# A change to a kernel

A Trainium2 kernel in raw Bass. Each change is traced through the code before it is run; then its result is given, and at the end why.

## The inputs

The reference program's inputs, by name, type and shape:

~~~text
L0_attn_x: float32 [16, 512, 128]
L0_attn_wave_w: float32 [16, 128]
L0_attn_wave_b: float32 [16]
L0_attn_kernel_w: float32 [512, 128]
L0_attn_kernel_b: float32 [512]
L0_attn_out_w: float32 [128, 128]
L0_ffn_w12: float32 [8, 512, 128]
L0_ffn_w3: float32 [8, 128, 256]
L0_ffn_gate_w: float32 [8, 128]
L0_c: float32 [16, 128]
L0_wmod: float32 [128, 768]
~~~

## The kernel

This version passes the check below. Parts that the changes do not touch are left out, as marked.

~~~python
import concourse.bass as bass
from concourse import mybir
from contextlib import ExitStack
B, L, C = 16, 512, 128
HEADS, D, TAPS, BINS = 8, 16, 32, 64
P = 128
RES = 8
HP = 64
PAIRS = B // 2
NJ = L // P
TILES = RES * HEADS
NR = PAIRS * RES
NT = PAIRS * TILES
# ... lines 14 to 16 left out
EDGES = BINS - 1
KALL = HEADS * PADK
ROWS = 32
# ... lines 20 to 23 left out
SCALE = 2.0 ** 27
GATE = 2.0 ** 90
EXPERTS, FF = 8, 256
HALVES = FF // P
TOP = 2
ASSIGNED = TOP * B * L
# ... lines 30 to 35 stand in the diff
EPS = 1e-5
MAX_FREQ, MIN_FREQ = 16.0, 1.0
def unit_order():
    order = [("ht", 0, 0), ("ht", 0, 1)] + [("ptt", 0, n) for n in range(4)] + [("count", 0), ("dl", 0, 0), ("dl", 0, 1)]
    for T in range(NT):
# ... lines 41 to 48 left out
        if h >= 6 and r == 3 and i:
            order.append(("h2", i - 1, h - 6))
        if h >= 6 and i + 1 < PAIRS:
            order += {2: [("ht", i + 1, h - 6)], 4: [("ptt", i + 1, h - 6)], 5: [("ptt", i + 1, h - 4)], 6: [("dl", i + 1, h - 6)]}.get(r, [])
    return order + [("h2", PAIRS - 1, 0), ("h2", PAIRS - 1, 1)]
def side_order():
    order = [("wave", 0), ("bins", 0), ("bins", 1)]
    for T in range(NT):
# ... lines 57 to 85 left out
def build(nc, x, wave_wT, wave_b, kern_wT, kern_b, out_wT, w12T, w3T, gateT, cT, wmod,
# ... lines 87 to 89 left out
    def rows(ap, extra):
        return bass.AP(ap.tensor, ap.offset, [list(ap.ap[0])] + [list(e) for e in extra])
# ... lines 92 to 100 left out
    slots = nc.dram_tensor("slot_scratch", [EXPERTS * CAP + SPARE * P, ROW], fp32, kind="Internal")
    yscr = nc.dram_tensor("y_scratch", [ASSIGNED + (EXPERTS + SPARE) * P, C], fp32, kind="Internal")
    ctx = ExitStack()
    with ctx:
        def sb(name, shape, dt=fp32):
            return ctx.enter_context(nc.sbuf_tensor(name, shape, dt))
# ... lines 107 to 113 left out
        tokpos = sb("tokpos", [P, RES + 1])
        ident = sb("ident", [P, P])
        identb = sb("identb", [P, P], bf16)
        iota = sb("iota", [P, EXPERTS])
# ... lines 118 to 128 left out
        mb = sb("mb", [P, 6, C])
        mb1 = sb("mb1", [P, 2, C])
        stats = sb("stats", [P, 2, RES, 6])
        mv = sb("mv", [P, 2, RES, 2])
        var = sb("var", [P, 2, RES])
        rstd = sb("rstd", [P, 2, RES])
# ... lines 135 to 163 left out
        hrow = sb("hrow", [P, TOP, RES, ROW])
        xo = sb("xo", [P, RES, C])
# ... lines 166 to 177 left out
        idrow = sb("idrow", [P, TOP, RES])
        trash = sb("trash", [P, EXPERTS + SPARE])
        tiles = sb("tiles", [P, SLOT_TILES + 1])
        rk = sb("rk", [P, RES + 1, EXPERTS])
        first = sb("first", [P, EXPERTS])
# ... lines 183 to 185 left out
        spots = sb("spots", [P, TOP, RES])
        spotu = sb("spotu", [P, TOP * RES], u32)
        padu = sb("padu", [P, EXPERTS], u32)
        fill = sb("fill", [P, EXPERTS])
        filli = sb("filli", [P, EXPERTS], i32)
        fillt = sb("fillt", [P, EXPERTS], i32)
        ntile = sb("ntile", [P, EXPERTS])
        upto = sb("upto", [P, 2, EXPERTS])
        hop = sb("hop", [P, EXPERTS])
# ... lines 195 to 200 stand in the diff
        flat = kn[:, :, :, :].rearrange("p s h k -> p (s h k)")
        wm = flat[:, 0:6 * C]
        stage = att[:, :, :].rearrange("p a n -> p (a n)")
        stages = [stage[:, 0:1024], stage[:, 1024:1536], stage[:, 1536:1536 + QUAD * EDGES]]
        zeros = flat[:, QUAD * 512:QUAD * 512 + KALL]
        w12 = flat[:, 0:EXPERTS * 2 * FF]
        w3 = hgr[:, PAIRS % 2, :]
        xt = dl[:, :, :, :, :].rearrange("p s j h k -> p (s j h k)")[:, 0:XRING * ROW].rearrange("p (s n) -> p s n", s=XRING)
        zrow = att[:, :, :].rearrange("p a n -> p (a n)")[:, 0:EXPERTS * ROW].rearrange("p (e n) -> p e n", n=ROW)
        xT = ee[:, 0, 0:2 * P].rearrange("p (s n) -> p s n", s=2)
        sh = ee[:, 1, :].rearrange("p (s n) -> p s n", s=2)
        hid = aw[:, 0, 0:512].rearrange("p (s n) -> p s n", s=2)
        hidT = aw[:, 1, 0:512].rearrange("p (s n) -> p s n", s=2)
        yrow = aw[:, 2, 0:YRING * P].rearrange("p (s n) -> p s n", s=YRING)
        idu = sb("idu", [P, XRING], u32)
        y1 = att[:, 0:4, :].rearrange("p a n -> p (a n)").rearrange("p (s n) -> p s n", s=2)
        y2 = att[:, 4:8, :].rearrange("p a n -> p (a n)").rearrange("p (s n) -> p s n", s=2)
        xm = [xc[:, 0, :], xc[:, 1, :], xc[:, 2, :]] + [ht[:, n, :, :].rearrange("p r t -> p (r t)") for n in range(2)]
        xm += [t[:, :, :].rearrange("p r c -> p (r c)") for t in (hx, h2t, xo)]
        gbm = yt[:, 0:RES // 2, :].rearrange("p r n -> p (r n)").rearrange("p (f c) -> p f c", c=C)
# ... lines 221 to 227 stand in the diff
        s_stage = [sem(f"stage_loaded{n}") for n in range(3)]
        s_in, s_late, s_kw = sem("modulation_inputs_loaded"), sem("late_consts_loaded"), sem("k_weights_scaled")
        s_fm, s_mp = sem("first_modulation_ready"), sem("first_modulation_on_rows")
        s_xl, s_rs1, s_rs2, s_h = sem("x_loaded"), sem("first_deviation"), sem("second_deviation"), sem("h_ready")
        s_c1, s_c2 = sem("first_centred"), sem("second_centred")
        s_in1, s_in2 = sem("first_inverse_ready"), sem("second_inverse_ready")
# ... lines 234 to 245 left out
        s_ga, s_ow, s_xo, s_gc, s_sc = sem("gains_loaded"), sem("out_weights_scaled"), sem("x_new"), sem("h2_ready"), sem("scores_read")
        s_oh, s_gd, s_tg, s_gate = (sem("choice_masks"), sem("score_gap"), sem("gap_tanh"),
                                           sem("gates_in_rows"))
        s_sd = sem("side_product")
        s_kept, s_m1, s_ch, s_pch = sem("pair_kept"), sem("first_modulation_loaded"), sem("dve_step"), sem("pool_step")
        s_rk, s_hk, s_slot, s_scat = sem("ranks_read"), sem("rows_ready"), sem("spots_ready"), sem("rows_scattered")
        s_w, s_spare, s_pad2, s_tab = sem("expert_weights_loaded"), sem("spare_filled"), sem("pad_spots_ready"), sem("tile_table_ready")
        s_pads = [sem(f"pads_scattered{e}") for e in range(EXPERTS)]
        s_zrow = sem("zero_rows_ready")
        s_xt = [sem(f"slots_loaded{n}") for n in range(XRING)]
        s_xp, s_xe, s_hp, s_si, s_hid = sem("slots_turned"), sem("slots_evicted"), sem("hidden_product"), sem("silu_ready"), sem("hidden_ready")
        s_up, s_ue, s_zp, s_ze, s_idu = sem("hidden_turned"), sem("hidden_evicted"), sem("expert_product"), sem("expert_rows"), sem("targets_ready")
# ... lines 258 to 274 left out
        def _(sp):
# ... lines 276 to 296 left out
            for n in range(SPARE):
                sp.dma_start(slots[EXPERTS * CAP + n * P:EXPERTS * CAP + n * P + P, :], hrow[:, 0, n, :]).then_inc(s_spare, 16)
# ... lines 299 to 315 left out
            def modulation_in(i):
# ... lines 317 to 319 left out
                for b in range(2):
                    sp.dma_start(mb[HP * b:HP * b + HP, :, :].rearrange("p a c -> p (a c)"), row[b]).then_inc(s_modld, 16)
            def gains_in(i):
                if i:
                    sp.wait_ge(s_ow, i)
                for b in range(2):
                    sp.dma_start(gab[:, b, :], bass.AP(modscr, (2 * i + b) * 6 * C + 2 * C, [[0, P], [1, C]])).then_inc(s_ga, 16)
# ... lines 327 to 356 left out
            def kept_out(i):
                sp.wait_ge(s_xo, 2 * i + 2)
                sp.dma_start(xscr[i, :, :], xo[:, :, :].rearrange("p r c -> p (r c)")).then_inc(s_kept, 16)
# ... lines 360 to 369 left out
            for i in range(PAIRS):
                for r in range(RES):
# ... lines 372 to 376 left out
                    if r == 1 and i:
                        kept_out(i - 1)
# ... lines 379 to 391 left out
                        bins_in(R + 2)
            sp.wait_ge(s_kf, NR)
            sp.wait_ge(s_kd, NR)
# ... lines 395 to 407 stand in the diff
                at = spots_of[j % 4]
                if j >= XRING:
                    sp.wait_ge(s_ze, j - XRING + 1)
                    sp.wait_ge(s_idu, j - XRING + 1)
                sp.dma_start(xt[:, s, :], slots[bass.ds(at, P), :]).then_inc(s_xt[s], 16)
# ... lines 413 to 418 left out
            def fetch(f, s):
                for k, dst in enumerate((y1, y2)):
                    o = (k * PAIRS + f) * RES * P
                    sp.dma_start(dst[:, s, :], yscr[o:o + RES * P, :].rearrange("(p r) c -> p (r c)", r=RES)).then_inc(s_xf[s], 16)
            def store(f):
                sp.wait_ge(s_o, f + 1)
# ... lines 425 to 432 stand in the diff
            for n in range(YRING):
                sp.wait_ge(s_ys[n], 16 * len(range(n, SLOT_TILES, YRING)))
            fetch(0, 0)
# ... lines 436 to 443 left out
        def _(pool):
# ... lines 445 to 453 left out
            def step(ins):
                steps_done[0] += 1
                ins.then_inc(s_pch, 1)
                pool.wait_ge(s_pch, steps_done[0])
            def polished(which, i):
                pool.wait_ge(s_rs1 if which == 0 else s_rs2, i + 1)
# ... lines 460 to 466 left out
                pool.tensor_scalar(shift[:, which, :], t, -1.0, None, ALU.mult).then_inc(s_in1 if which == 0 else s_in2, 1)
# ... lines 468 to 472 left out
            def first_norm(i, half):
                pool.wait_ge(s_c1, RES * (i - 1) + RES // 2 * (half + 1))
# ... lines 475 to 478 left out
            def second_norm(i, half):
                pool.wait_ge(s_c2, RES * i + RES // 2 * (half + 1))
                last = modulated(hrow[:, 0, :, 0:C], mb[:, 4, :], mb[:, 3, :], half)
                if half:
                    last.then_inc(s_gc, 1)
            def out_weights(i):
# ... lines 485 to 487 left out
                pool.tensor_tensor(owg[:, :, :].rearrange("p (b g) c -> p b g c", b=2), ow[:, :, :].rearrange("p (b g) c -> p b g c", b=2),
                                   rows(gab[:, 0, :], [[C, 2], [0, HALF], [1, C]]), ALU.mult).then_inc(s_ow, 1)
            def rows_kept(i):
                pool.wait_ge(s_gc, i + 1)
                pool.tensor_copy(hrow[:, 1, :, 0:C], hrow[:, 0, :, 0:C])
                pool.tensor_scalar(hrow[:, :, :, C], idrow[:, :, :], float(i * RES * P), None, ALU.add).then_inc(s_hk, 1)
            def gates(i):
                pool.wait_ge(s_tg, i + 1)
                pool.tensor_scalar(hrow[:, 0, :, C + 1], tg[:, :], 0.5, 0.5, ALU.mult, ALU.add)
                pool.tensor_scalar(hrow[:, 1, :, C + 1], tg[:, :], -0.5, 0.5, ALU.mult, ALU.add).then_inc(s_gate, 1)
            def scattered(i, r, pace):
                pool.wait_ge(s_aw, pace)
                if r == 0:
                    pool.wait_ge(s_slot, i + 1)
                    pool.wait_ge(s_hk, i + 1)
                    pool.wait_ge(s_gate, i + 1)
                for k in range(TOP):
                    pool.indirect_dma_start(out=slots[:, :], out_offset=bass.IndirectOffsetOnAxis(ap=spotu[:, k * RES + r:k * RES + r + 1], axis=0),
                                            in_=hrow[:, k, r, :], in_offset=None).then_inc(s_scat, 16)
# ... lines 507 to 538 left out
            def edge_terms(R):
# ... lines 540 to 544 left out
                pool.tensor_tensor(kr[:, R % 2, :], kr[:, R % 2, :], kd[:, R % 2, :], ALU.mult).then_inc(s_kr, 1)
            def ends(R):
                k = kn[:, R % KRING, :, :]
                pool.wait_ge(s_eld[R % 2], 16 * (R // 2 + 1))
                pool.tensor_scalar(ka[:, R % 2, :, 0], k[:, :, LO], TAPS * SCALE, None, ALU.mult).then_inc(s_kf, 1)
# ... lines 550 to 554 left out
            pool.tensor_copy(identb[:, :], ident[:, :]).then_inc(s_set, 1)
# ... lines 556 to 561 left out
            pool.tensor_copy(hrow[:, 0, 0:SPARE, C], trash[:, EXPERTS:EXPERTS + SPARE]).then_inc(s_zrow, 1)
# ... lines 563 to 569 left out
            for i in range(PAIRS):
                last, more = i - 1, i + 1 < PAIRS
                for r in range(RES):
# ... lines 573 to 595 left out
                    if r == 0:
                        if more:
                            polished(0, i + 1)
                        if i >= 2:
                            scattered(i - 2, 6, R * HEADS + 6)
                    if r == 1 and i:
                        polished(1, last)
                    if r == 1 and more:
# ... lines 604 to 607 left out
                    if r == 3:
                        if more:
                            params(i + 1)
                        if i:
                            rows_kept(last)
                    if r == 5 and i:
                        scattered(last, 0, R * HEADS + 5)
                    if r == 6 and i:
                        scattered(last, 2, R * HEADS + 5)
                    if r == 7 and i:
# ... lines 618 to 638 stand in the diff
                pool.indirect_dma_start(out=yscr[:, :], out_offset=bass.IndirectOffsetOnAxis(ap=idu[:, s:s + 1], axis=0),
                                        in_=yrow[:, y, :], in_offset=None).then_inc(s_ys[y], 16)
        @block.scalar
        def _(act):
# ... lines 643 to 645 left out
            for n in range(2):
                act.activation(mod[:, n * 384:n * 384 + 384], ps[n][0:B, 0:384], ACT.Copy).then_inc(s_silu, 1)
            act.wait_ge(s_stage[0], 16)
            act.activation(cn[:, :, :].rearrange("p q n -> p (q n)"), stages[0], ACT.Copy).then_inc(s_cast, 1)
            def h_turned(i, n):
                act.wait_ge(s_at, UNIT["ht", i, n] + 1)
                act.activation(ht[:, i % 2, 4 * n:4 * n + 4, :].rearrange("p r t -> p (r t)"), ps_t[UNIT["ht", i, n] % 2][:, :], ACT.Copy).then_inc(s_ev, 1)
            def centred(which, i, r):
                if r == 0:
                    act.wait_ge(s_in2 if which else s_in1, i + 1)
                    if which and i:
                        act.wait_ge(s_scat, 16 * TOP * RES * i)
                    elif which:
# ... lines 659 to 662 left out
                src = xo[:, r, :] if which else xc[:, i % 3, r * C:r * C + C].rearrange("p (h d) -> p h d", d=D)
                dst = hrow[:, 0, r, 0:C] if which else by_head(hx[:, r, :])
                act.activation(dst, src, ACT.Identity, bias=shift[:, which, r:r + 1], scale=rstd[:, which, r:r + 1]).then_inc(s_c2 if which else s_c1, 1)
            def waves(i):
                act.wait_ge(s_wv, i + 1)
                act.activation(freq[:, :, :], rows(wv[:, 0, 0:1], [[2, TILES]]), ACT.Tanh, scale=0.5)
                act.activation(rows(x3[:, 0, 2:3], [[3, TILES]]), rows(wv[:, 0, 1:2], [[2, TILES]]), ACT.Tanh).then_inc(s_tanh, 1)
            def params_turned(i, n):
                act.wait_ge(s_at, UNIT["ptt", i, n] + 1)
                act.activation(ptt[:, i % 2, 4 * n:4 * n + 4, :].rearrange("p r t -> p (r t)"), ps_t[UNIT["ptt", i, n] % 2][:, :], ACT.Copy).then_inc(s_ev, 1)
            def steps_turned(i, b):
                act.wait_ge(s_at, UNIT["dl", i, b] + 1)
                act.activation(dl[:, i % 2, :, :, D * b:D * b + D], ps_t[UNIT["dl", i, b] % 2][:, :].rearrange("p (j d h) -> p j h d", h=HEADS, d=D),
                               ACT.Copy).then_inc(s_ev, 1)
            def h2_turned(i, n):
                act.wait_ge(s_at, UNIT["h2", i, n] + 1)
                act.activation(h2t[:, 4 * n:4 * n + 4, :].rearrange("p r t -> p (r t)"), ps_t[UNIT["h2", i, n] % 2][:, :], ACT.Copy).then_inc(s_ev, 1)
            def gap_tanh(i):
                act.wait_ge(s_gd, i + 1)
                if i:
                    act.wait_ge(s_gate, i)
                act.activation(tg[:, :], gd[:, :], ACT.Tanh, scale=0.5).then_inc(s_tg, 1)
            def counted(R):
                act.wait_ge(s_at, UNIT["count", R] + 1)
                if R >= 2:
                    act.wait_ge(s_kr, R - 1)
                act.activation(en[:, R % 2, :], ps_t[UNIT["count", R] % 2][:, 0:HEADS * EDGES], ACT.Identity, scale=SCALE).then_inc(s_ev, 1)
            def gap(T):
# ... lines 691 to 694 left out
                act.activation(ps_s[T % BANKS][:, :], ps_s[T % BANKS][:, :], ACT.Relu, scale=f27[:, i % 2, r, h:h + 1]).then_inc(s_e, 1)
            def tile_evicted(T):
# ... lines 697 to 700 left out
                act.activation(att[:, h, :], ps_t[UNIT["tile", T] % 2][:, :], ACT.Copy).then_inc(s_ev, 1)
            def edge_evicted(R, g):
# ... lines 703 to 705 left out
                act.activation(att[:, HEADS + g, :], ps_t[UNIT["edge", R, g] % 2][:, :], ACT.Copy).then_inc(s_ev, 1)
            def copied(R):
# ... lines 708 to 711 left out
                act.activation(yt[:, r, :], ps_y[:, 0:HALF * P], ACT.Copy).then_inc(s_yy, 1)
# ... lines 713 to 722 left out
            for T in range(NT):
                i, R, r, h = T // TILES, T // HEADS, T // HEADS % RES, T % HEADS
                last, more = i - 1, i + 1 < PAIRS
# ... lines 726 to 729 left out
                if h == 1 and R + 1 < NR:
                    counted(R + 1)
# ... lines 732 to 737 left out
                if i:
                    if 1 <= h + RES * (r - 2) <= RES:
                        centred(1, last, h + RES * (r - 2) - 1)
                    if r == 3 and h >= 6:
                        h2_turned(last, h - 6)
                    if (r, h) == (4, 5):
                        gap_tanh(last)
                if more:
# ... lines 746 to 751 left out
                    if r == 4 and h >= 6:
                        params_turned(i + 1, h - 6)
                    if r == 5 and h >= 6:
                        params_turned(i + 1, h - 4)
# ... lines 756 to 764 stand in the diff
                    act.wait_ge(s_hid, j - 1)
                act.activation(sh[:, j % 2, :], ps_h[j % 2][:, 0:FF], ACT.Silu).then_inc(s_si, 1)
            def hidden_out(j):
# ... lines 768 to 780 stand in the diff
                    silu(j + 1)
# ... lines 782 to 787 stand in the diff
            pe.wait_ge(s_silu, 1)
            for n in range(2):
                nc.tensor.matmul(ps[n][0:B, 0:384], cs[:, :], wm[:, n * 384:n * 384 + 384], start=True, stop=True).then_inc(s_modps, 1)
            pe.wait_ge(s_fm, 1)
            for b in range(2):
                last = nc.tensor.matmul(side[HP * b:HP * b + HP, 0:2 * C], rows(ident[0:B, b:b + 1], [[0, HP]]), mod[:, 0:2 * C], start=True, stop=True)
# ... lines 794 to 805 left out
            def aside(*tag):
# ... lines 807 to 809 left out
                if u:
# ... lines 811 to 813 left out
                    elif old[0] == "rank":
                        pe.wait_ge(s_rk, old[1] + 1)
                    elif old[0] == "out":
                        pe.wait_ge(s_xo, 2 * old[1] + old[2] + 1)
                    elif old[0] == "gate":
                        pe.wait_ge(s_sc, old[1] + 1)
# ... lines 820 to 829 left out
            def h2_turned(i, n):
                if n == 0:
                    pe.wait_ge(s_gc, i + 1)
                bank = unit("h2", i, n)
                for r in range(4):
                    last = nc.tensor.transpose(bank[:, r * P:r * P + P], hrow[:, 0, 4 * n + r, 0:C], ident[:, :])
                last.then_inc(s_at, 1)
# ... lines 837 to 933 left out
            def scores(i):
                pe.wait_ge(s_ev, EVICTION["h2", i, 1])
                if i == 0:
                    pe.wait_ge(s_late, NLATE)
                bank = aside("gate", i)
                for r in range(RES):
                    last = nc.tensor.matmul(bank[:, r * 8:r * 8 + 8], h2t[:, r, :], gw[:, :], start=True, stop=True)
                last.then_inc(s_sd, 1)
            def ranks(i):
                pe.wait_ge(s_oh, i + 1)
                bank = aside("rank", i)
                nc.tensor.matmul(bank[:, 0:(RES + 1) * EXPERTS], tri[:, 0, :], both[:, :, :].rearrange("p r e -> p (r e)"), start=True, stop=False)
                for r in range(RES):
                    n = RES - r
                    last = nc.tensor.matmul(bank[:, (r + 1) * EXPERTS:(RES + 1) * EXPERTS], tri[:, 1, :],
                                            rows(both[:, r, 0:1], [[0, n], [1, EXPERTS]]), start=False, stop=(r == RES - 1))
                last.then_inc(s_sd, 1)
# ... lines 951 to 966 left out
            for T in range(NT):
                i, R, r, h = T // TILES, T // HEADS, T // HEADS % RES, T % HEADS
                last, more = i - 1, i + 1 < PAIRS
# ... lines 970 to 992 left out
                if i:
                    if (r, h) == (0, 7):
                        outputs(last, 1)
                    if r == 3 and h >= 6:
                        h2_turned(last, h - 6)
                    if (r, h) == (4, 1):
                        scores(last)
                    if (r, h) == (5, 1):
                        ranks(last)
                if more:
# ... lines 1003 to 1010 left out
                    if r == 6 and h >= 6:
                        steps_turned(i + 1, h - 6)
                if (r, h) == (6, 1):
# ... lines 1014 to 1028 stand in the diff
                    pe.wait_ge(s_hid, j - 1)
# ... lines 1030 to 1053 stand in the diff
                                                                                min_val=0, max_val=EXPERTS - 1)[1]
                if j + 2 < SLOT_TILES:
                    slots_turned(j + 2)
                if 0 <= j + 1 < SLOT_TILES:
                    hidden(j + 1)
                if 0 <= j < SLOT_TILES:
                    hidden_turned(j)
                if 0 <= j - 1 < SLOT_TILES:
                    second(j - 1)
        @block.vector
        def _(dve):
            n = [0]
            base = [0]
            def link(ins):
                n[0] += 1
                ins.then_inc(s_ch, 1)
                dve.wait_ge(s_ch, base[0] + n[0])
            def fence():
                nc.vector.memset(cell[:, :], 0.0)
            def spread(which, src, n):
                for r in range(4 * n, 4 * n + 4):
                    ins = nc.vector.bn_stats(stats[:, which, r, :], src[:, r * C:r * C + C])
                link(ins)
            def deviation(which, done):
                fence()
                for r in range(RES):
                    ins = nc.vector.bn_aggr(mv[:, which, r, :], stats[:, which, r, :])
                link(ins)
                nc.vector.tensor_tensor(var[:, which, :], rows(mv[:, which, 0, 1:2], [[2, RES]]), tiny[:, :], ALU.add).then_inc(done, 1)
# ... lines 1083 to 1096 left out
            nc.vector.tensor_scalar(mod[:, C:2 * C], mod[:, C:2 * C], 1.0, None, ALU.add).then_inc(s_fm, 1)
            dve.wait_ge(s_in1, 1)
            for r in range(RES):
                ins = nc.vector.tensor_scalar(by_head(hx[:, r, :]), xc[:, 0, r * C:r * C + C].rearrange("p (h d) -> p h d", d=D), mv[:, 0, r, 0:1], rstd[:, 0, r:r + 1], ALU.subtract, ALU.mult)
# ... lines 1101 to 1103 left out
            nc.vector.tensor_tensor(hx[:, :, :], hx[:, :, :], rows(side[:, 0:1], [[0, RES], [1, C]]), ALU.add).then_inc(s_h, 1)
            dve.wait_ge(s_silu, 3)
            link(nc.vector.tensor_scalar(mod[:, 4 * C:5 * C], mod[:, 4 * C:5 * C], 1.0, None, ALU.add))
            for a in (2, 5):
# ... lines 1108 to 1112 left out
                nc.vector.tensor_tensor(g, msign[:, :], mabs[:, :], ALU.mult).then_inc(s_mod, 1)
# ... lines 1114 to 1116 left out
            nc.vector.tensor_scalar(kbias[:, :], kbias[:, :], 1 / SCALE, None, ALU.mult).then_inc(s_kw, 1)
            dve.wait_ge(s_late, NLATE)
            link(nc.vector.tensor_scalar(first[:, :], iota[:, :], float(CAP), None, ALU.mult))
            def ranks_read(i):
                dve.wait_ge(s_sd, SIDE["rank", i] + 1)
                link(nc.vector.tensor_copy(rk[:, :, :].rearrange("p r e -> p (r e)"), side[:, 0:(RES + 1) * EXPERTS]))
                nc.vector.memset(cell[:, :], 0.0).then_inc(s_rk, 1)
            def spotted(i, part):
                if part == 0:
                    link(nc.vector.tensor_tensor(spot[:, :, :], rk[:, 0:RES, :], rows(first[:, :], [[0, RES], [1, EXPERTS]]), ALU.add))
                    nc.vector.tensor_tensor(first[:, :], first[:, :], rk[:, RES, :], ALU.add)
                    nc.vector.tensor_tensor(spot1[:, :, :], oh1[:, :, :], spot[:, :, :], ALU.mult)
                    link(nc.vector.tensor_tensor(spot2[:, :, :], oh2[:, :, :], spot[:, :, :], ALU.mult))
                else:
                    nc.vector.reduce_sum(spots[:, 0, :], spot1[:, :, :], AX.X)
                    link(nc.vector.reduce_sum(spots[:, 1, :], spot2[:, :, :], AX.X))
                    if i:
                        dve.wait_ge(s_scat, 16 * TOP * RES * i)
                    nc.vector.tensor_copy(spotu[:, :], spots[:, :, :].rearrange("p k r -> p (k r)")).then_inc(s_slot, 1)
            def waves(i):
                dve.wait_ge(s_sd, SIDE["wave", i] + 1)
                nc.vector.tensor_tensor(wv[:, :, :], side[:, 0:RES * 16].rearrange("p (r w) -> p r w", w=16),
                                        rows(wbias[:, :], [[0, RES], [1, 2 * HEADS]]), ALU.add).then_inc(s_wv, 1)
            def periods(i):
                dve.wait_ge(s_tanh, i + 1)
                half = (MAX_FREQ - MIN_FREQ) / 2
                f = freq[:, :, :].rearrange("p r h -> p (r h)")
                link(nc.vector.scalar_tensor_tensor(f, f, half, middle[:, :], ALU.mult, ALU.add))
                nc.vector.reciprocal(rows(x3[:, 0, 0:1], [[3, TILES]]), f).then_inc(s_fa, 1)
            def binned(R):
# ... lines 1147 to 1151 left out
                nc.vector.tensor_tensor(kn[:, R % KRING, :, LO:LO + BINS], side[:, :].rearrange("p (h k) -> p h k", k=BINS),
                                        kbias[:, :].rearrange("p (h k) -> p h k", k=BINS), ALU.add).then_inc(s_kn, 1)
            def weighted(T):
# ... lines 1155 to 1163 left out
                for a, b, o in ((0, r, 0), (r, RES, 1)):
                    if a < b:
                        ins = nc.vector.scalar_tensor_tensor(dst[:, a:b, :], src[:, a:b, :], -TAPS * SCALE,
                                                             rows(ks[:, R % 2, h, o:o + 1], [[0, b - a], [1, HP]]), ALU.max, ALU.mult)
                ins.then_inc(s_aw, 1)
# ... lines 1169 to 1174 left out
            def new_x(i, n):
                dve.wait_ge(s_sd, SIDE["out", i, n] + 1)
                if i:
                    dve.wait_ge(s_kept, 16 * i)
                nc.vector.tensor_tensor(xo[:, 4 * n:4 * n + 4, :].rearrange("p r c -> p (r c)"), side[:, :],
                                        xc[:, i % 3, 4 * n * C:4 * n * C + 4 * C], ALU.add).then_inc(s_xo, 1)
            def scores(i):
                dve.wait_ge(s_sd, SIDE["gate", i] + 1)
                link(nc.vector.tensor_copy(sc[:, :, :], side[:, 0:RES * 8].rearrange("p (r e) -> p r e", e=8)))
                nc.vector.memset(cell[:, :], 0.0).then_inc(s_sc, 1)
                for r in range(RES):
                    ins = nc.vector.max(top[:, r, :], sc[:, r, :])
                link(ins)
            def choices(i):
                fence()
                for r in range(RES):
                    ins = nc.vector.max_index(topi[:, r, :], top[:, r, :], sc[:, r, :])
                link(ins)
                if i:
                    dve.wait_ge(s_tg, i)
                nc.vector.tensor_tensor(gd[:, :], rows(top[:, 0, 0:1], [[8, RES]]), rows(top[:, 0, 1:2], [[8, RES]]), ALU.subtract).then_inc(s_gd, 1)
            def masks(i):
                link(nc.vector.tensor_copy(topf[:, :, :], topi[:, :, :]))
                it = rows(iota[:, :], [[0, RES], [1, EXPERTS]])
# ... lines 1199 to 1204 stand in the diff
            binned(1)
            for T in range(2):
                weighted(T)
            for T in range(NT):
                i, R, r, h = T // TILES, T // HEADS, T // HEADS % RES, T % HEADS
                last, more = i - 1, i + 1 < PAIRS
                if T + 2 < NT:
# ... lines 1212 to 1216 left out
                if more:
# ... lines 1218 to 1227 left out
                if i:
# ... lines 1229 to 1234 left out
                    if (r, h) == (4, 2):
                        scores(last)
                    if (r, h) == (4, 4):
                        choices(last)
                    if (r, h) == (4, 5):
                        masks(last)
                    if (r, h) == (5, 2):
                        ranks_read(last)
                    if (r, h) == (5, 3):
# ... lines 1244 to 1249 stand in the diff
                    second_spread(i, 0)
            i = PAIRS - 1
# ... lines 1252 to 1300 stand in the diff
                    dve.wait_ge(s_up, j - 1)
                nc.vector.tensor_tensor(hid[:, j % 2, :], sh[:, j % 2, :], ps_h[j % 2][:, FF:2 * FF], ALU.mult).then_inc(s_hid, 1)
            def targets(j):
                s = j % XRING
                dve.wait_ge(s_xt[s], 16 * (j // XRING + 1))
                if j >= XRING:
                    dve.wait_ge(s_ys[j % YRING], 16 * ((j - XRING) // YRING + 1))
                nc.vector.tensor_copy(idu[:, s:s + 1], xt[:, s, C:C + 1]).then_inc(s_idu, 1)
# ... lines 1309 to 1311 left out
            for j in range(SLOT_TILES):
                if j + 2 < SLOT_TILES:
                    slots_out(j + 2)
# ... lines 1315 to 1320 stand in the diff
                dve.wait_ge(s_xf[s], 32 * (f // 2 + 1))
                if f >= 2:
                    dve.wait_ge(s_out[s], 16 * (f // 2))
                link(nc.vector.tensor_tensor(xf[:, s, :], y1[:, s, :], y2[:, s, :], ALU.add))
                link(nc.vector.tensor_tensor(xf[:, s, :].rearrange("p (r c) -> p r c", c=C), xf[:, s, :].rearrange("p (r c) -> p r c", c=C),
                                             rows(gbm[:, f, :], [[0, RES], [1, C]]), ALU.mult))
                nc.vector.tensor_tensor(xf[:, s, :], xf[:, s, :], xm[f], ALU.add).then_inc(s_o, 1)
def kernel(**inputs):
# ... lines 1329 to 1342 left out
    ends = np.zeros((ROWS, EDGES))
# ... lines 1344 to 1390 left out
    data, args = {}, []
# ... lines 1392 to 1399 left out
~~~

## The check

Each version is built for the chip and then run in the instruction-level simulator with its race detector on. The run must end, and the outputs must be finite and agree with the reference within bounds. A version can fail by a data race, a semaphore race, a deadlock, NaN or inf, wrong values, a read of memory that it has not written, or a refusal by the build. The simulator fills memory that was never written with NaN and refuses most reads of bytes that still belong to an earlier tile. The race detector takes semaphore waits and drains, with what follows from them, as order. Queue order serves between TensorE's matmuls and transposes, except in the row-tile case below; on another engine it does not order a compute instruction's write after an earlier compute instruction's read, whatever the distance. It also counts as data races, when nothing orders them, two engines on one PSUM bank and 32-partition quadrant, reads included; two matmuls from different row tiles of one tiling mode into one bank and quadrant; and two Pool instructions in which different Q7 cores both read or both write the same 16 partitions, the cores being counted from each operand's start partition. A wait on an engine's compute instruction covers its earlier compute instructions. Most reads of SBUF or PSUM bytes last written under another tensor's name are refused, padding included.

## Change 1, to the kernel above

~~~diff
--- before.py
+++ after.py
@@ -30,6 +30,7 @@
 CAP = B * L + P
 SLOT_TILES = ASSIGNED // P + EXPERTS - 1
 SPARE = EXPERTS - 1
+EARLY = 104
 ROW = C + 2
 XRING = 12
 YRING = 4
@@ -195,6 +196,8 @@
         past = sb("past", [P, SLOT_TILES + 1])
         which = sb("which", [P, SLOT_TILES + 1])
         where = sb("where", [P, SLOT_TILES + 1])
+        early = sb("early", [P, EXPERTS + 1])
+        taken = sb("taken", [P, EXPERTS + 1])
         whichi = sb("whichi", [P, SLOT_TILES + 1], i32)
         wherei = sb("wherei", [P, SLOT_TILES + 1], i32)
         cell = sb("cell", [P, 1])
@@ -221,7 +224,7 @@
         xf = ka[:, :, :, :].rearrange("p s h k -> p s (h k)")
         ps = [pb(f"ps{n}") for n in range(8)]
         ps_s, ps_t, ps_y, side = ps[0:BANKS], ps[4:6], ps[6], ps[7]
-        ps_x, ps_h, ps_u, ps_z = ps[0:2], ps[2:4], ps[4:6], ps[6:8]
+        ps_x, ps_u, ps_h, ps_z = ps[0], ps[1], ps[2:4], ps[6]
         s_const, s_mod, s_modst, s_modld = sem("consts_loaded"), sem("mod_done"), sem("mod_stored"), sem("mod_loaded")
         s_silu, s_modps, s_zero = sem("silu_done"), sem("mod_product"), sem("edges_zeroed")
         s_cast, s_set = sem("const_cast"), sem("setup_done")
@@ -395,13 +398,9 @@
             sp.dma_start(w12, w12T).then_inc(s_w, 16)
             sp.wait_ge(s_y, 2 * HALF * NR)
             sp.dma_start(w3.rearrange("p (k c) -> p k c", c=C), w3T.rearrange("k p c -> p k c")).then_inc(s_w, 16)
-            kept_out(PAIRS - 1)
-            sp.wait_ge(s_kept, 16 * PAIRS)
             spots_of = [None] * 4
             def slots_in(j):
                 s = j % XRING
-                if j < EXPERTS:
-                    sp.wait_ge(s_pads[j], 16)
                 if j % 4 == 0:
                     spots_of[:] = nc.values_load_multi_w_load_instructions(wherei[0:1, j:j + 4], engines=(mybir.EngineType.SP,),
                                                                            min_val=0, max_val=EXPERTS * CAP + (SPARE - 1) * P)[1]
@@ -425,8 +424,18 @@
                 sp.dma_start(oflat[f, :, :], xf[:, f % 2, :]).then_inc(s_out[f % 2], 16)
             sp.wait_ge(s_tab, 1)
             sp.wait_ge(s_spare, 16 * SPARE)
-            sp.wait_ge(s_scat, 16 * TOP * RES * PAIRS)
+            sp.wait_ge(s_scat, 16 * TOP * RES * (PAIRS - 1))
             for j in range(SLOT_TILES):
+                if j == XRING:
+                    kept_out(PAIRS - 1)
+                if j == 2 * XRING:
+                    sp.wait_ge(s_kept, 16 * PAIRS)
+                    sp.wait_ge(s_sc, PAIRS)
+                if j == EARLY:
+                    sp.wait_ge(s_tab, 2)
+                    sp.wait_ge(s_scat, 16 * TOP * RES * PAIRS)
+                    for e in range(EXPERTS):
+                        sp.wait_ge(s_pads[e], 16)
                 slots_in(j)
                 if j >= 2 * XRING and j - 2 * XRING < PAIRS:
                     kept_in(j - 2 * XRING)
@@ -618,21 +627,34 @@
                         scattered(last, 4, R * HEADS + 5)
             i = PAIRS - 1
             for r in range(5, RES):
-                scattered(i - 1, r, NT)
+                scattered(i - 1, r, NT - 2 * (RES - r))
             polished(1, i)
             pool.wait_ge(s_yy, NR)
             pool.memset(zrow[:, :, 0:C], 0.0)
             pool.memset(zrow[:, :, C + 1:ROW], 0.0)
             step(pool.tensor_copy(zrow[:, :, C], trash[:, 0:EXPERTS]))
-            rows_kept(i)
-            gates(i)
-            for r in range(RES):
-                scattered(i, r, NT)
-            pool.wait_ge(s_pad2, 1)
-            for e in range(EXPERTS):
+            def last_scattered(n):
+                r, k = n // TOP, n % TOP
+                if n == 0:
+                    pool.wait_ge(s_slot, i + 1)
+                    pool.wait_ge(s_hk, i + 1)
+                    pool.wait_ge(s_gate, i + 1)
+                pool.indirect_dma_start(out=slots[:, :], out_offset=bass.IndirectOffsetOnAxis(ap=spotu[:, k * RES + r:k * RES + r + 1], axis=0),
+                                        in_=hrow[:, k, r, :], in_offset=None).then_inc(s_scat, 16)
+            def pads_out(e):
+                if e == 0:
+                    pool.wait_ge(s_pad2, 1)
                 pool.indirect_dma_start(out=slots[:, :], out_offset=bass.IndirectOffsetOnAxis(ap=padu[:, e:e + 1], axis=0),
                                         in_=zrow[:, e, :], in_offset=None).then_inc(s_pads[e], 16)
             for j in range(SLOT_TILES):
+                if j == 5:
+                    rows_kept(i)
+                if j == 12:
+                    gates(i)
+                if 17 <= j < 17 + TOP * RES:
+                    last_scattered(j - 17)
+                if 33 <= j < 33 + EXPERTS:
+                    pads_out(j - 33)
                 s, y = j % XRING, j % YRING
                 pool.wait_ge(s_ze, j + 1)
                 pool.wait_ge(s_idu, j + 1)
@@ -756,9 +778,6 @@
                     if r == 6 and h >= 6:
                         steps_turned(i + 1, h - 6)
             copied(NR - 1)
-            for n in range(2):
-                h2_turned(PAIRS - 1, n)
-            gap_tanh(PAIRS - 1)
             def silu(j):
                 act.wait_ge(s_hp, j + 1)
                 if j >= 2:
@@ -768,13 +787,13 @@
                 act.wait_ge(s_up, j + 1)
                 if j >= 2:
                     act.wait_ge(s_zp, j - 1)
-                act.activation(hidT[:, j % 2, :], ps_u[j % 2][:, 0:FF], ACT.Copy).then_inc(s_ue, 1)
+                act.activation(hidT[:, j % 2, :], ps_u[:, 0:FF], ACT.Copy).then_inc(s_ue, 1)
             def rows_out(j):
                 s, y = j % XRING, j % YRING
                 act.wait_ge(s_zp, j + 1)
                 if j >= YRING:
                     act.wait_ge(s_ys[y], 16 * (j // YRING))
-                act.activation(yrow[:, y, :], ps_z[j % 2][:, 0:C], ACT.Identity, scale=xt[:, s, C + 1:C + 2]).then_inc(s_ze, 1)
+                act.activation(yrow[:, y, :], ps_z[:, 0:C], ACT.Identity, scale=xt[:, s, C + 1:C + 2]).then_inc(s_ze, 1)
             silu(0)
             for j in range(SLOT_TILES):
                 if j + 1 < SLOT_TILES:
@@ -782,6 +801,10 @@
                 hidden_out(j)
                 if j:
                     rows_out(j - 1)
+                if j in (6, 7):
+                    h2_turned(PAIRS - 1, j - 6)
+                if j == 11:
+                    gap_tanh(PAIRS - 1)
             rows_out(SLOT_TILES - 1)
         @block.tensor
         def _(pe):
@@ -1014,15 +1037,11 @@
                     outputs(i, 0)
             weigh(NR - 1, 1)
             outputs(PAIRS - 1, 1)
-            for n in range(2):
-                h2_turned(PAIRS - 1, n)
-            scores(PAIRS - 1)
-            ranks(PAIRS - 1)
             def slots_turned(j):
                 pe.wait_ge(s_xt[j % XRING], 16 * (j // XRING + 1))
-                if j >= 2:
-                    pe.wait_ge(s_xe, j - 1)
-                nc.tensor.transpose(ps_x[j % 2][:, 0:P], xt[:, j % XRING, 0:C], ident[:, :]).then_inc(s_xp, 1)
+                if j >= 1:
+                    pe.wait_ge(s_xe, j)
+                nc.tensor.transpose(ps_x[:, 0:P], xt[:, j % XRING, 0:C], ident[:, :]).then_inc(s_xp, 1)
             def hidden(j):
                 pe.wait_ge(s_xe, j + 1)
                 if j >= 2:
@@ -1030,24 +1049,31 @@
                 nc.tensor.matmul(ps_h[j % 2][:, :], xT[:, j % 2, :], w12[:, bass.ds(experts[j % 8] * (2 * FF), 2 * FF)], start=True, stop=True).then_inc(s_hp, 1)
             def hidden_turned(j):
                 pe.wait_ge(s_hid, j + 1)
-                if j >= 2:
-                    pe.wait_ge(s_ue, j - 1)
+                if j >= 1:
+                    pe.wait_ge(s_ue, j)
                 for k in range(HALVES):
-                    last = nc.tensor.transpose(ps_u[j % 2][:, k * P:k * P + P], hid[:, j % 2, k * P:k * P + P], ident[:, :])
+                    last = nc.tensor.transpose(ps_u[:, k * P:k * P + P], hid[:, j % 2, k * P:k * P + P], ident[:, :])
                 last.then_inc(s_up, 1)
             def second(j):
                 pe.wait_ge(s_ue, j + 1)
-                if j >= 2:
-                    pe.wait_ge(s_ze, j - 1)
+                if j >= 1:
+                    pe.wait_ge(s_ze, j)
                 for k in range(HALVES):
-                    last = nc.tensor.matmul(ps_z[j % 2][:, 0:C], hidT[:, j % 2, k * P:k * P + P], w3[:, bass.ds(experts[j % 8] * (HALVES * C) + k * C, C)],
+                    last = nc.tensor.matmul(ps_z[:, 0:C], hidT[:, j % 2, k * P:k * P + P], w3[:, bass.ds(experts[j % 8] * (HALVES * C) + k * C, C)],
                                             start=(k == 0), stop=(k == HALVES - 1))
                 last.then_inc(s_zp, 1)
             experts = [None] * 8
             pe.wait_ge(s_tab, 1)
             pe.wait_ge(s_w, 32)
-            pe.wait_ge(s_rk, PAIRS)
             for j in range(-2, SLOT_TILES + 1):
+                if j in (6, 7):
+                    h2_turned(PAIRS - 1, j - 6)
+                if j == 9:
+                    scores(PAIRS - 1)
+                if j == 13:
+                    ranks(PAIRS - 1)
+                if j + 2 == EARLY:
+                    pe.wait_ge(s_tab, 2)
                 if (j + 2) % 4 == 0 and j + 2 < SLOT_TILES:
                     n = (j + 2) % 8
                     experts[n:n + 4] = nc.values_load_multi_w_load_instructions(whichi[0:1, j + 2:j + 6], engines=(mybir.EngineType.PE,),
@@ -1199,6 +1225,44 @@
                 nc.vector.tensor_tensor(oh1[:, :, :], it, rows(topf[:, 0, 0:1], [[8, RES], [0, EXPERTS]]), ALU.is_equal)
                 link(nc.vector.tensor_tensor(oh2[:, :, :], it, rows(topf[:, 0, 1:2], [[8, RES], [0, EXPERTS]]), ALU.is_equal))
                 nc.vector.tensor_tensor(both[:, 0:RES, :], oh1[:, :, :], oh2[:, :, :], ALU.add).then_inc(s_oh, 1)
+            def counted(more):
+                link(nc.vector.scalar_tensor_tensor(filli[:, :], iota[:, :], -float(CAP), first[:, :], ALU.mult, ALU.add))
+                link(nc.vector.tensor_scalar(fill[:, :], filli[:, :], float(more), None, ALU.add))
+                link(nc.vector.tensor_copy(fillt[:, :], fill[:, :]))
+                link(nc.vector.tensor_scalar(filli[:, :], fillt[:, :], 7, None, ALU.arith_shift_right))
+                link(nc.vector.tensor_copy(ntile[:, :], filli[:, :]))
+            def summed():
+                link(nc.vector.tensor_copy(upto[:, 0, :], ntile[:, :]))
+                for k, d in enumerate((1, 2, 4)):
+                    a, b = upto[:, k % 2, :], upto[:, 1 - k % 2, :]
+                    nc.vector.tensor_copy(b[:, 0:d], a[:, 0:d])
+                    link(nc.vector.tensor_tensor(b[:, d:EXPERTS], a[:, d:EXPERTS], a[:, 0:EXPERTS - d], ALU.add))
+            def hops():
+                link(nc.vector.tensor_scalar(hop[:, :], ntile[:, :], -float(P), float(CAP), ALU.mult, ALU.add))
+            def early_taken():
+                nc.vector.memset(early[:, 0:1], 0.0)
+                link(nc.vector.memset(taken[:, EXPERTS:EXPERTS + 1], 0.0))
+                link(nc.vector.tensor_scalar(early[:, 1:EXPERTS + 1], upto[:, 1, :], float(EARLY), None, ALU.min))
+                link(nc.vector.tensor_tensor(taken[:, 0:EXPERTS], early[:, 1:EXPERTS + 1], early[:, 0:EXPERTS], ALU.subtract))
+            def late_counted():
+                link(nc.vector.tensor_tensor(ntile[:, :], ntile[:, :], taken[:, 0:EXPERTS], ALU.subtract))
+            def late_hops():
+                hops()
+                link(nc.vector.tensor_tensor(past[:, 0:EXPERTS], taken[:, 1:EXPERTS + 1], taken[:, 0:EXPERTS], ALU.subtract))
+                link(nc.vector.scalar_tensor_tensor(hop[:, :], past[:, 0:EXPERTS], float(P), hop[:, :], ALU.mult, ALU.add))
+            def places(a, b):
+                link(nc.vector.tensor_scalar(where[:, a:b], tiles[:, 0:b - a], float(P), None, ALU.mult))
+                if a:
+                    link(nc.vector.scalar_tensor_tensor(where[:, a:b], rows(taken[:, 0:1], [[0, b - a]]), float(P), where[:, a:b], ALU.mult, ALU.add))
+                link(nc.vector.memset(which[:, a:b], 0.0))
+            def passed(a, b, e):
+                link(nc.vector.tensor_scalar(past[:, 0:b - a], tiles[:, 0:b - a], upto[:, 1, e:e + 1], None, ALU.is_ge))
+                nc.vector.scalar_tensor_tensor(where[:, a:b], past[:, 0:b - a], hop[:, e:e + 1], where[:, a:b], ALU.mult, ALU.add)
+                link(nc.vector.tensor_tensor(which[:, a:b], which[:, a:b], past[:, 0:b - a], ALU.add))
+            def table_set(a, b):
+                link(nc.vector.tensor_scalar(which[:, a:b], which[:, a:b], float(EXPERTS - 1), None, ALU.min))
+                nc.vector.tensor_copy(whichi[:, a:b], which[:, a:b])
+                nc.vector.tensor_copy(wherei[:, a:b], where[:, a:b]).then_inc(s_tab, 1)
             waves(0)
             periods(0)
             binned(0)
@@ -1244,6 +1308,20 @@
                         spotted(last, 0)
                     if (r, h) == (5, 4):
                         spotted(last, 1)
+                if i == PAIRS - 1:
+                    if (r, h) == (6, 0):
+                        counted(0)
+                    if (r, h) == (6, 1):
+                        summed()
+                    if (r, h) == (6, 2):
+                        hops()
+                        early_taken()
+                    if (r, h) == (6, 3):
+                        places(0, EARLY)
+                    if (r, h) in ((6, 4), (6, 5), (6, 6), (6, 7), (7, 0), (7, 1), (7, 2), (7, 3)):
+                        passed(0, EARLY, RES * (r - 6) + h - 4)
+                    if (r, h) == (7, 4):
+                        table_set(0, EARLY)
                 if (r, h) == (6, 2):
                     new_x(i, 0)
                 if (r, h) == (7, 5):
@@ -1252,49 +1330,28 @@
             new_x(i, 1)
             second_spread(i, 1)
             deviation(1, s_rs2)
-            dve.wait_ge(s_in2, PAIRS)
-            dve.wait_ge(s_scat, 16 * TOP * RES * i)
-            dve.wait_ge(s_gate, i)
             h2 = hrow[:, 0, :, 0:C]
-            for r in range(RES):
-                ins = nc.vector.tensor_scalar(h2[:, r, :], xo[:, r, :], mv[:, 1, r, 0:1], rstd[:, 1, r:r + 1], ALU.subtract, ALU.mult)
-            link(ins)
-            link(nc.vector.tensor_tensor(h2, h2, rows(mb[:, 4, :], [[0, RES], [1, C]]), ALU.mult))
-            nc.vector.tensor_tensor(h2, h2, rows(mb[:, 3, :], [[0, RES], [1, C]]), ALU.add).then_inc(s_gc, 1)
-            scores(i)
-            choices(i)
-            masks(i)
-            ranks_read(i)
-            spotted(i, 0)
-            spotted(i, 1)
-            link(nc.vector.tensor_scalar(fill[:, :], first[:, :], tokpos[:, RES:RES + 1], None, ALU.add))
-            nc.vector.tensor_copy(padu[:, :], fill[:, :]).then_inc(s_pad2, 1)
-            link(nc.vector.scalar_tensor_tensor(filli[:, :], iota[:, :], -float(CAP), first[:, :], ALU.mult, ALU.add))
-            link(nc.vector.tensor_scalar(fill[:, :], filli[:, :], float(P - 1), None, ALU.add))
-            link(nc.vector.tensor_copy(fillt[:, :], fill[:, :]))
-            link(nc.vector.tensor_scalar(filli[:, :], fillt[:, :], 7, None, ALU.arith_shift_right))
-            link(nc.vector.tensor_copy(ntile[:, :], filli[:, :]))
-            link(nc.vector.tensor_copy(upto[:, 0, :], ntile[:, :]))
-            for k, d in enumerate((1, 2, 4)):
-                a, b = upto[:, k % 2, :], upto[:, 1 - k % 2, :]
-                nc.vector.tensor_copy(b[:, 0:d], a[:, 0:d])
-                link(nc.vector.tensor_tensor(b[:, d:EXPERTS], a[:, d:EXPERTS], a[:, 0:EXPERTS - d], ALU.add))
-            ends = upto[:, 1, :]
-            link(nc.vector.tensor_scalar(hop[:, :], ntile[:, :], -float(P), float(CAP), ALU.mult, ALU.add))
-            nc.vector.tensor_scalar(where[:, :], tiles[:, :], float(P), None, ALU.mult)
-            link(nc.vector.memset(which[:, :], 0.0))
-            for e in range(EXPERTS):
-                link(nc.vector.tensor_scalar(past[:, :], tiles[:, :], ends[:, e:e + 1], None, ALU.is_ge))
-                nc.vector.scalar_tensor_tensor(where[:, :], past[:, :], hop[:, e:e + 1], where[:, :], ALU.mult, ALU.add)
-                link(nc.vector.tensor_tensor(which[:, :], which[:, :], past[:, :], ALU.add))
-            link(nc.vector.tensor_scalar(which[:, :], which[:, :], float(EXPERTS - 1), None, ALU.min))
-            link(nc.vector.tensor_copy(whichi[:, :], which[:, :]))
-            nc.vector.tensor_copy(wherei[:, :], where[:, :]).then_inc(s_tab, 1)
+            def last_centred(half):
+                if half == 0:
+                    dve.wait_ge(s_in2, PAIRS)
+                    dve.wait_ge(s_scat, 16 * TOP * RES * i)
+                    dve.wait_ge(s_gate, i)
+                for r in range(4 * half, 4 * half + 4):
+                    ins = nc.vector.tensor_scalar(h2[:, r, :], xo[:, r, :], mv[:, 1, r, 0:1], rstd[:, 1, r:r + 1], ALU.subtract, ALU.mult)
+                link(ins)
+            def last_scaled():
+                link(nc.vector.tensor_tensor(h2, h2, rows(mb[:, 4, :], [[0, RES], [1, C]]), ALU.mult))
+            def last_shifted():
+                nc.vector.tensor_tensor(h2, h2, rows(mb[:, 3, :], [[0, RES], [1, C]]), ALU.add).then_inc(s_gc, 1)
+            def last_fills():
+                link(nc.vector.tensor_scalar(fill[:, :], first[:, :], tokpos[:, RES:RES + 1], None, ALU.add))
+                nc.vector.tensor_copy(padu[:, :], fill[:, :]).then_inc(s_pad2, 1)
+                counted(P - 1)
             def slots_out(j):
                 dve.wait_ge(s_xp, j + 1)
                 if j >= 2:
                     dve.wait_ge(s_hp, j - 1)
-                nc.vector.tensor_copy(xT[:, j % 2, :], ps_x[j % 2][:, 0:P]).then_inc(s_xe, 1)
+                nc.vector.tensor_copy(xT[:, j % 2, :], ps_x[:, 0:P]).then_inc(s_xe, 1)
             def hidden(j):
                 dve.wait_ge(s_si, j + 1)
                 if j >= 2:
@@ -1315,6 +1372,34 @@
                 if j + 1 < SLOT_TILES:
                     hidden(j + 1)
                 targets(j)
+                if j in (1, 2):
+                    last_centred(j - 1)
+                if j == 3:
+                    last_scaled()
+                if j == 4:
+                    last_shifted()
+                if j == 9:
+                    scores(i)
+                if j == 10:
+                    choices(i)
+                if j == 11:
+                    masks(i)
+                if j == 13:
+                    ranks_read(i)
+                if j in (14, 15):
+                    spotted(i, j - 14)
+                if j == 16:
+                    last_fills()
+                if j == 17:
+                    late_counted()
+                    summed()
+                if j == 18:
+                    late_hops()
+                    places(EARLY, SLOT_TILES)
+                if 19 <= j < 19 + EXPERTS:
+                    passed(EARLY, SLOT_TILES, j - 19)
+                if j == 27:
+                    table_set(EARLY, SLOT_TILES)
             dve.wait_ge(s_xm, 16 * (3 * PAIRS - 1))
             for f in range(PAIRS):
                 s = f % 2
~~~

### Trace

1. Hunks in order.
- `EARLY = 104`.
- New SBUF `early`, `taken`, [P, 9] fp32.
- Expert banks: `ps_x`=ps[0], `ps_u`=ps[1], `ps_h`=ps[2:4], `ps_z`=ps[6]; ps[4:6] and ps[7] stay with `ps_t` and `side`.
- SP: `kept_out(7)`, the `s_kept` wait and the per-tile `s_pads` waits leave the head.
- SP loop: `s_scat` wait covers 7 pairs; `kept_out` at j=12; `s_kept`, `s_sc` at 24; `s_tab`>=2, `s_scat`, `s_pads` at 104.
- Pool: new pace for pair 6; `rows_kept` at 5, `gates` at 12, scatters at 17..32, pads at 33..40.
- ACT: `h2_turned` at 6, 7; `gap_tanh` at 11; single `ps_u`, `ps_z`.
- PE: `h2_turned` at 6, 7; `scores` 9; `ranks` 13; waits tightened from j-1 to j; `s_rk` wait removed; `s_tab`>=2 at j=102.
- DVE: table code split into functions; early table in tiles (6,0)..(7,4) of pair 7; last pair and late table at j=1..27.

2. Numbers. ASSIGNED=16384, SLOT_TILES=135, CAP=8320, NT=512, one pair scatters 256 of `s_scat`. Seven pairs give 14336 rows, 112 tiles, less at most 8 partial tiles: at least 104 full tiles. `EARLY` fits, so the early table points only at full tiles of pairs 0 to 6. `spotted(6,0)` updates `first` at (5,3), ahead of `counted(0)` at (6,0). `passed` gets e=0..3 for r=6, h=4..7 and 8+0-4=4..7 for r=7.

3. Late table. `hop[e] = CAP - P*(ntile-taken)[e] + P*(taken[e+1]-taken[e])`, start `taken[0]*P`. After passing expert 0 at local tile t: tP + taken0·P + CAP - P·late0 + P·taken1 - P·taken0 = CAP + P(t - late0 + taken1), the right row. `taken[:,8]` is memset to 0, so spare tiles land at 8·CAP onward. `early[:,0:1]` is written before the linked `taken` memset, whose wait covers it.

4. Table reads by the sequencers. The first table writes columns 0..103, the second 104..134. Column 135 was written before (`where[:, :]`, 136 wide); now no printed line writes it. SP at j=132 loads `wherei[0:1, 132:136]`. PE at j=130 loads `whichi[0:1, 132:136]`. Both include column 135. Is it initialised elsewhere? No printed line writes `whichi` or `wherei` outside `table_set`, and the old code had no need for another writer. So an unwritten read waits at the end of the expert loop, if the run gets there. The loads at column 104 are gated: SP `j == EARLY`, PE `j + 2 == EARLY`, both `s_tab`>=2 before the load.

5. Start of the expert phase, aliased SBUF. Previously `s_tab` came after the whole last pair; now it is raised at tile (7,4) of pair 7. `xt` aliases `dl`. SP's first `slots_in` follows `s_kf`, `s_kd`>=NR, `s_y`>=2·HALF·NR and `s_scat`>=1792. Pool's last scatter of pair 6 waits `s_aw`>=510. `s_y` at its full count is the last PE weigh; the readers of `dl` are left out, so that order is not decided. PE work waits `s_w`>=32, which follows `s_y` full; ACT's `sh`, `hidT`, `yrow` and DVE's `hid`, `xT` hang off PE.

6. Banks at the start. `ps_x`=ps[0] was ps[0:2] before; `ps_h` is unchanged. `ps_u`=ps[1] is a `ps_s` bank whose readers (`gap`, `weighted`) precede the last weigh. `ps_z`=ps[6]=`ps_y`: last read is ACT `copied(63)`. PE `second(0)` waits `s_ue`>=1, raised by ACT's `hidden_out(0)`, which follows `copied(NR - 1)`; a wait covers earlier ACT instructions. Single-bank reuse: `slots_turned(j)` waits `s_xe`>=j, `hidden_turned(j)` `s_ue`>=j, `second(j)` `s_ze`>=j, each the previous reader.

7. `zrow` and `att`. Pool waits `s_yy`>=64 before the memsets, unchanged. `y1`, `y2` are fetched after all `s_ys`, and the pads were waited at j=104.

8. Deadlock check, early trips. DVE `last_centred(0)` at j=1 waits `s_in2`>=8 (Pool `polished`, before its loop), `s_scat`>=1792, `s_gate`>=7: all earlier. `s_gc`=8 at DVE j=4. Pool `rows_kept` at j=5 and PE `h2_turned` at j=6 wait on it; DVE through j=4 needs `s_xp`>=7 (PE j=4) and `s_si`>=6 (PE j=4). PE j=9 `scores` needs ACT j=7, which needs `s_up`>=8 (PE j=7). DVE `scores` at the end of j=9: PE's j=9 start needs nothing later. DVE j=9 itself needs `s_xp`>=12 from PE j=9, after PE's scores; no cycle. `gap_tanh` at ACT j=11 needs `s_gd` from DVE j=10. PE `ranks` at 13 needs DVE `masks` at 11 and `s_sc`. Pool `gates` at 12 needs ACT j=11. Pool j=17 needs `s_slot`=8 from DVE j=15, whose `targets(15)` needs Pool's row 3. `kept_out(7)` at SP j=12 needs `s_xo`>=16, raised before the loop. No cycle appears.

9. Is `s_scat`>=1792 met by different increments? Pair 7's scatters wait `s_slot`>=8, raised after DVE's own `s_scat`>=1792 wait in `spotted(7,1)`. So the first 1792 are always pairs 0 to 6. SP's wait is passed before j=0, and DVE j=15 depends on SP's loads. `s_tab`>=1 is always the early increment.

10. `slots` in DRAM. Early loads read full tiles below the fill; pair 7's scatters and pads write at or above the fill of seven pairs. Rows are disjoint. The scatter's `out=slots[:, :]` names the whole tensor while SP loads j=17..40 are in flight; whether the detector tracks indexed rows is not stated, and the Trainium skill does not say. This stays a possibility only.

11. `kept_in` from j=24 writes into `xm`, which includes `h2t`, `ht`, `hx`. SP waits `s_sc`>=8 (PE finished `h2t`) and `s_kept`. The body of `kept_in` is left out.

12. `hrow` and `mb`. DVE writes `h2` after 1792; Pool `rows_kept` and PE transposes only read plane 0 columns 0:C after `s_gc`. Pool writes column C, C+1 and plane 1, after pair 6's scatters by way of `s_gc`. Neighbours on DVE: `places` now links the first write. `passed` leaves the `where` update unlinked, then links the next op, which covers it. `past` rewrite in `passed` follows the linked `hop` read. `table_set`'s `whichi` copy is covered by the `s_tab` increment on the next instruction. `last_fills`: `padu` copy reads `fill`, then `counted` links one op before rewriting `fill`; covered. `counted(0)` passes `float(0)`, a legal immediate. `cell` memsets: unchanged pattern. `counted(P - 1)` reads `first`, written unlinked in `spotted` and covered by later links.

13. PSUM `side` and `ps_t` in the expert loop: `aside("gate")` waits `s_xo`; `unit` is left out. DVE reads ps[7] while ACT reads ps[6]: different banks. ACT `silu` and DVE `hidden` on `ps_h` are ordered by `s_si`.

14. Weighing. No printed race or cycle is certain. The whole-tensor scatter (step 10) and the `dl` alias (step 5) are possible races and would come earlier. Column 135 of `whichi` and `wherei` is read at j=130 and j=132 on every schedule, with no printed writer. An int32 load of NaN bits would also fall outside the bounds `min_val` to `max_val`. The forecast is an unwritten read at the last table load.

Verdict before the run: it reads memory that it has not written, or goes out of bounds (chance of passing: 10 in 100).

### Result

The version read memory that it had not written, or went out of bounds.

~~~text
RuntimeError: Attempt to read data for sbuf tensor wherei (id: 96) accessed memory that's partially uninitialized
~~~

## Trying a fix

Step 4 found this: `wherei` is refused because SP's last load, `wherei[0:1, 132:136]`, includes the unwritten column 135. The same gap affects PE's `whichi[0:1, 132:136]`. Each late `places`, `passed` and `table_set` call must end at `SLOT_TILES + 1`, restoring the width of 136.

~~~diff
--- before.py
+++ after.py
@@ -1396,9 +1396,9 @@
                 if j == 18:
                     late_hops()
-                    places(EARLY, SLOT_TILES)
+                    places(EARLY, SLOT_TILES + 1)
                 if 19 <= j < 19 + EXPERTS:
-                    passed(EARLY, SLOT_TILES, j - 19)
+                    passed(EARLY, SLOT_TILES + 1, j - 19)
                 if j == 27:
-                    table_set(EARLY, SLOT_TILES)
+                    table_set(EARLY, SLOT_TILES + 1)
             dve.wait_ge(s_xm, 16 * (3 * PAIRS - 1))
             for f in range(PAIRS):
~~~

The late calls now write columns 104 to 135, 32 of the 136 columns that `tiles` and the tables hold. Column 135 gets 8·CAP + P·(135 - total tiles). No wait changes. The run had reached SP j=132, so a deadlock is unlikely; a race that the stop hid, through the `dl` alias or left-out lines, remains the main risk. Chance of passing: 80 in 100.

The patched version passed the check.

The run confirms that column 135 was the fault; the patched version was not run on a chip. The patch cures it: the late calls now compute that column in `where`, `which`, `wherei` and `whichi`. It adds no wait and gives up nothing of the change. No run tested the three edits apart. The fear of a race behind the stop, which leaned on left-out lines, was not borne out.

## Why change 1 failed

The rule comes from the check: a sequencer's load of memory that was never written is refused, even where the loaded value goes unused. Tiles end at 134, so column 135 is never used as an address or an expert. Before the change, the full-width `tensor_copy(wherei[:, :], where[:, :])` and its twin for `whichi` protected the last load. What a stale value outside `max_val` does on a chip is not run.

The trace in hindsight. The forecast before the run was right, and step 4 decided it. The second unwritten read, `whichi` at PE j=130, is closed by the same `table_set` edit in the patched version. Two doubts are settled for the checker: the patched version keeps the scatter into `slots[:, :]` (step 10) and the `xt`/`dl` alias (step 5), and no race was reported. Steps 5, 11 and 13 rested on left-out lines (`dl` readers, `kept_in`, `unit`), as did the `ps_s` readers in step 6. Step 14's remark on NaN bits against `max_val` was a guess, not run.

To carry over. When a full-width table write is split into ranges `a:b`, compare their union with the widest read: a load in groups of four runs past the last used index into the padding column, which needs a writer too.
